# A change to a kernel

A Trainium2 kernel in raw Bass. Each change is traced through the code before it is run; then its result is given, and at the end why.

## The inputs

The reference program's inputs, by name, type and shape:

~~~text
x: float32 [1250, 1024]
src: int32 [20000]
dst: int32 [20000]
edge_weight: float32 [20000]
L0_gnn_wenc: float32 [500, 1024]
L0_gnn_benc: float32 [500]
L0_gnn_wdec: float32 [1024, 500]
L0_gnn_bdec: float32 [1024]
L0_gnn_conv_weight: float32 [500, 500]
L0_gnn_lin_weight: float32 [500, 500]
L0_ffn_rhs: float32 [1024, 1024]
L1_gnn_W1: float32 [1024, 512]
L1_gnn_b1: float32 [512]
L1_gnn_Wg: float32 [4, 1024, 1]
L1_gnn_bg: float32 [4, 1]
L1_ffn_W_r: float32 [1024, 1024]
L1_ffn_W_k: float32 [1024, 1024]
L1_ffn_W_v: float32 [1024, 1024]
L1_ffn_mu_r: float32 [1024]
L1_ffn_mu_k: float32 [1024]
~~~

## The kernel

This version passes the check below. Parts that the changes do not touch are left out, as marked.

~~~python
from contextlib import ExitStack
import concourse.bass as bass
from concourse import mybir
F32 = mybir.dt.float32
BF16 = mybir.dt.bfloat16
F32R = mybir.dt.float32r
I32 = mybir.dt.int32
I16 = mybir.dt.int16
ALU = mybir.AluOpType
ACT = mybir.ActivationFunctionType
AX = mybir.AxisListType
N, D, E = 1250, 1024, 20000
TN = 125
NT = N // TN
CH = E // TN
EMB = 500
MB = EMB // TN
KD = D // 128
H = 512
STEPS = 4
W = 22
NWIN = -(-N // W)
PADN = 1275
HALF = 512
# ... lines 25 to 30 stand in the diff
ACCS = 4
ROW_AT = [5, 2, 1]
STEP_AHEAD = 4
GROUND = 2
INPUT_AT = {1: 8, 5: 9}
TURN_LATE = 2
HI_AT = {16: 0, 18: 1}
LO_AT = {12: 0, 17: 1}
PARTS = 3 * NT
SLOTS = 4
ENC, CONV, LIN = 3 * MB, NT, 3 * MB
LATER = ENC + CONV + LIN
DENSE = ENC * KD + (CONV + LIN) * MB
EARLY = 4
STARTS = 8
ZERO = 1275
POOL_ZEROS = 2
ROOT_ZEROS = [(2, 5), (5, 6), (6, 7)]
ZEROS_AT = {0: (7, 8), 2: (8, 9), 3: (9, 17), 4: (17, 18), 5: (18, 19), 6: (19, 20)}
WEIGH_AT = {7: (0,), 8: (1,), 9: (2, 3)}
XIN = 5
WENC_PARTS = 4
# ... lines 53 to 59 stand in the diff
HN = HT * TN
BLOCKS = 3 * KD
HP = HN + 1
HGROUPS = [(0, 314), (314, 312)]
REAL = [(0, 314), (314, 311)]
OPERAND = [0, 1, 1, 0]
MIX_AT = {5: (0, 1, 2, 3), 6: (4, 5, 6), 7: (7,)}
STORES = [(0, 4), (4, 6), (6, 8)]
ARENA = 52360
ROWS = [(0, 112), (112, TN)]
LANDED = 16 * len(ROWS)
SPLIT = 35744
def group_end(n):
    if n < MB:
        return SPREAD + (KD - SPREAD // MB) * (n + 1)
    return KD * min(n + 1, ENC) + MB * max(n + 1 - ENC, 0)
def dense_at(i):
    if i < SPREAD:
        return i % MB, i // MB
    if i < MB * KD:
        n, k = divmod(i - SPREAD, KD - SPREAD // MB)
        return n, SPREAD // MB + k
    if i < ENC * KD:
        return divmod(i, KD)
    j, k = divmod(i - ENC * KD, MB)
# ... lines 85 to 89 left out
def build(nc, x, src, dst, edge_w, wenc_t, benc, wdec_t, bdec, conv, lin_t, rhs, W1, b1, Wg, bg,
          W_ffn, mu_r, mu_k, out):
    with ExitStack() as ctx:
        def sem(name):
            return ctx.enter_context(nc.semaphore(name))
# ... lines 95 to 99 left out
        def own(name, off, shape, dt=F32R):
            return nc.alloc_sbuf_tensor_at(name, shape, dt, offset=arena_base + 4 * off)
        def aligned(off):
            return -(-off // 8) * 8
        def at(off, n, rows=TN):
            if off + n <= SPLIT:
                return arena_low[0:rows, off:off + n]
            return arena_high[0:rows, off - SPLIT:off - SPLIT + n]
        def tiles(off, a, b, rows=TN):
            return at(off, a * b, rows).rearrange("p (a b) -> p a b", b=b)
        edges = tiles(0, 2 * NT, PADN)
        counts = edges[:, NT:2 * NT, :]
        X = tiles(0, NT, D)
        o_tail = NT * D
        assert PADN >= N + W
        raw2 = [at(o_tail + b * D, D, 128) for b in range(2)]
        xT = [tiles(o_tail + b * D, KD, TN, 128) for b in range(2)]
# ... lines 117 to 123 stand in the diff
        g_lo = own("g_lo", NT * PADN + NT * N // 2, [128, NT, H])
        w1 = tiles(NT * PADN + NT * N // 2 + GROUND * H, KD, H, 128)
        assert GROUND + KD <= NT
# ... lines 127 to 147 stand in the diff
        y = [at(o_e + (2 + b) * D, D) for b in range(2)]
        convw = tiles(o_e, MB, EMB)
        linw = tiles(o_c, MB, EMB)
# ... lines 151 to 161 stand in the diff
        def columns(i, k=1):
            return at(o_f + i * CH, k * CH)
        e_int = columns(0, 2).bitcast(I32).rearrange("p (a c) -> p a c", a=2)
        e_f = columns(2, 2).rearrange("p (a c) -> p a c", a=2)
        e_w = columns(4)
        w_part = columns(5, 3).rearrange("p (a c) -> p a c", a=3)
        src_lo, s0, s1, s2, key0, key = (columns(8 + i) for i in range(6))
        base_i = columns(14).bitcast(I32)
        extremes = at(o_d, 2 * CH).rearrange("p (a c) -> p a c", a=2)
        reduced = at(o_d + 2 * CH, 2 * CH).rearrange("p (a c) -> p a c", a=2)
        as_bf16 = at(o_d + 4 * CH, CH // 2).bitcast(BF16)
        hot_words = 252 + NT * W // 2
        o_hot = [o_e + 3 * D, o_e + 3 * D + hot_words, o_f + 15 * CH, o_f + 15 * CH + hot_words]
        assert len(o_hot) == SLOTS and 2 * hot_words <= D and o_hot[3] + hot_words <= ARENA
        lo_hot = [at(o, 252).bitcast(BF16).rearrange("p (a s) -> p a s", a=4) for o in o_hot]
        win_hot = [at(o + 252, NT * W // 2).bitcast(BF16) for o in o_hot]
        w_raw = [own(f"w_raw{b}", o_tail + b * D, [128, D], F32) for b in range(2)]
        o_xop = [aligned(o_tail + 2 * D), o_a]
        x_hi = [own(f"x_hi{b}", o_xop[b], [128, KD, HP]) for b in range(2)]
        x_lo = [own(f"x_lo{b}", aligned(o_xop[b] + KD * HP), [128, KD, HP]) for b in range(2)]
        o_mixed = aligned(o_xop[0] + 2 * KD * HP)
        mixed = [at(o_mixed + b * HP, HP, 128) for b in range(2)]
        o_w = [aligned(NT * PADN + NT * N // 2 + NT * H), aligned(o_f + 2 * D + 2 * HN - D)]
        w_hi = [own(f"w_hi{b}", aligned(o_e + 2 * D) + b * D, [128, D]) for b in range(2)]
        w_lo = [own(f"w_lo{b}", o_w[b], [128, D]) for b in range(2)]
        xl = tiles(o_c, KD, HN + 1, 128)
        gates = tiles(o_c + KD * (HN + 1), KD, HN, 128)
        o_mixt = o_c + KD * (2 * HN + 1)
        mixt = [at(o_mixt + b * HN, HN, 128) for b in range(2)]
        yl = [at(o_f, D), at(o_f + D, D)] + [at(NT * PADN + i * D, D) for i in range(HT - 2)]
        turn_banks = [(6, 7), (2, 3), (4, 5)]
        assert (HT - 2) * D <= NT * N // 2
        def place(c):
            return c if c < HT else 0
        def banks_of(c):
            return turn_banks[place(c) % 3]
# ... lines 198 to 204 stand in the diff
        ones = sb("ones", [128, 128])
        iota = sb("iota", [128, NT * W], BF16)
        win_start = sb("win_start", [128, NWIN])
        st = sb("st", [128, 2 * 12])
        mv = sb("mv", [128, 2 * 2])
        std = sb("std", [128, 2])
        rstd = sb("rstd", [128, 2])
        warm = sb("warm", [128, 1])
        warm_b = sb("warm_b", [128, 2], BF16)
        eps = sb("eps", [128, 1])
        flag = sb("flag", [128, 4])
        npass_i = sb("npass_i", [128, 1], I32)
        benc_c = sb("benc_c", [128, MB])
# ... lines 218 to 228 left out
        ps = ctx.enter_context(nc.psum_tensor("ps", [128, 8, HALF], F32))
        def bank(i, n=HALF, rows=TN, o=0):
            return ps[0:rows, i, o:o + n]
        def row_bank(k, g, n):
            return bank(5 - (k * len(GROUPS) + g) % 2, n)
        def tanh_slot(p, n):
            return bank(6 + p % 2, n)
        def input_bank(t):
            return 3 if t == NT - 1 else (4, 7)[t % 2]
        def integer_bank(t, h):
            return bank((5 if t % 2 else 0) + h)
        def tile_of(a, t):
            return a[:, bass.ds(t, 1), :].rearrange("p a d -> p (a d)")
        ld_edges, ld_benc, ld_conv, ld_lin, ld_dec = (sem("ld_edges"), sem("ld_benc"), sem("ld_conv"),
                                                        sem("ld_lin"), sem("ld_dec"))
        ld_enc = [sem(f"ld_enc{i}") for i in range(WENC_PARTS)]
        ld_x = [sem(f"ld_x{b}") for b in range(XIN)]
        ld_staged, ld_X = sem("ld_staged"), [sem(f"ld_X{i}") for i in range(NT - STAGED)]
        ld_raw1 = [sem("ld_raw1_0"), sem("ld_raw1_1")]
        ld_raw2 = [sem("ld_raw2_0"), sem("ld_raw2_1")]
        ld_w1, ld_b1, ld_small, ld_bdec = sem("ld_w1"), sem("ld_b1"), sem("ld_small"), sem("ld_bdec")
        ld_wg = [sem("ld_wg0"), sem("ld_wg1")]
        ld_block = [sem("ld_block0"), sem("ld_block1")]
        consts = sem("consts")
        matrices_zero, plain_ready, part01_ready, part2_ready, deg_rows = (
            sem("matrices_zero"), sem("plain_ready"), sem("part01_ready"), sem("part2_ready"), sem("deg_rows"))
        ln_var, ln_std, ln_step, ln_out = sem("ln_var"), sem("ln_std"), sem("ln_step"), sem("ln_out")
        turned, turned_out = sem("turned"), sem("turned_out")
        prep, prep_max, npass_set, window_set = sem("prep"), sem("prep_max"), sem("npass_set"), sem("window_set")
        hot_ready, chunk_sum, chunk_added, edges_done = (sem("hot_ready"), sem("chunk_sum"), sem("chunk_added"),
                                                         sem("edges_done"))
# ... lines 260 to 265 stand in the diff
        q_step, q_rounded, q_turned, q_copied = sem("q_step"), sem("q_rounded"), sem("q_turned"), sem("q_copied")
        int_mm, int_scaled, x2_ready = sem("int_mm"), sem("int_scaled"), sem("x2_ready")
        g0_mm, g0_out, g0_added, dots = sem("g0_mm"), sem("g0_out"), sem("g0_added"), sem("dots")
        bias_set, diag_set, a_row, tanh_out = sem("bias_set"), sem("diag_set"), sem("a_row"), sem("tanh_out")
        m_set, hi_set, lo_set, g_hi_set, g_lo_set = (sem("m_set"), sem("hi_set"), sem("lo_set"), sem("g_hi_set"),
                                                     sem("g_lo_set"))
        slot_free, g_mm, g_out, x3_ready = sem("slot_free"), sem("g_mm"), sem("g_out"), sem("x3_ready")
        mu_set, part_mix, mix_set, x_hi_set, x_lo_set = (sem("mu_set"), sem("part_mix"), sem("mix_set"),
                                                         sem("x_hi_set"), sem("x_lo_set"))
        half_turned, half_copied, col_set = sem("half_turned"), sem("half_copied"), sem("col_set")
        zero_col = sem("zero_col")
        w_hi_set, w_lo_set, block_mm = sem("w_hi_set"), sem("w_lo_set"), sem("block_mm")
        relu_set = sem("relu_set")
# ... lines 279 to 285 left out
        NG = LATER + 3 * MB
        NM = STEPS * PARTS
        part_list = [(g, t0, cnt, s) for g, (t0, cnt) in enumerate(GROUPS) for s in range(NT)]
# ... lines 289 to 293 left out
        def _(sp):
            wenc_k = wenc_t.rearrange("(k p) m -> p k m", p=128)
            for t in range(NT):
# ... lines 297 to 303 left out
                for i in WENC_AT.get(t, ()):
                    k = slice(i * KD // WENC_PARTS, (i + 1) * KD // WENC_PARTS)
# ... lines 306 to 318 left out
            move_rows(sp, wdec, wdec_t.rearrange("(k p) m -> p k m", p=TN), ld_dec)
            sp.wait_ge(edges_done, 1)
            move_rows(sp, bdec_row, bdec.partition_broadcast(TN), ld_bdec)
            for k in range(2, KD):
                sp.wait_ge(rmax, k - 1)
                sp.dma_start(raw1[k % 2], rhs_t[:, k, :]).then_inc(ld_raw1[k % 2], 16)
            sp.wait_ge(counts_set, NT + 1)
            move_rows(sp, x_staged, x_t[:, 0:STAGED, :], ld_staged)
# ... lines 327 to 329 left out
            for k in range(KD):
# ... lines 331 to 333 left out
                if k < NT - STAGED:
                    t = STAGED + k
# ... lines 336 to 356 left out
            def store(half, d0, d1):
                sp.wait_ge(y_out, 2 * (half * KD + d1))
                nodes, columns = slice(half * HT, (half + 1) * HT), slice(d0 * 128, d1 * 128)
                move_rows(sp, out_t[:, nodes, columns], X[:, nodes, columns], stored)
# ... lines 361 to 365 left out
            sp.wait_ge(stored, LANDED * (1 + len(STORES)))
        @block.gpsimd
        def _(pool):
            pool.memset(eps[:], EPS).then_inc(consts, 1)
            pool.memset(ones[:], 1.0).then_inc(consts, 1)
            for i in range(POOL_ZEROS):
                pool.memset(at(i * ZERO, ZERO), 0.0).then_inc(matrices_zero, 1)
# ... lines 373 to 398 left out
            pool.tensor_tensor(deg_sum_rows, counts[:, 0, 0:N], counts[:, 1, 0:N], ALU.add).then_inc(deg_rows, 1)
            for s in range(2, NT):
                pool.wait_ge(deg_rows, s - 1)
                pool.tensor_tensor(deg_sum_rows, deg_sum_rows, counts[:, s, 0:N], ALU.add).then_inc(deg_rows, 1)
            pool.wait_ge(rmax, KD)
            pool.wait_ge(counts_set, 2)
            pool.partition_all_reduce(inv_row, rs_row, 128, bass.bass_isa.ReduceOp.absmax).then_inc(rmax_all, 1)
            def add_bias(t):
                xt = x_staged[:, t, :] if t < STAGED else X[:, t, :]
                pool.tensor_tensor(xt, xt, bdec_row, ALU.add).then_inc(xb_ready, 1)
            pool.wait_ge(ld_bdec, LANDED)
            pool.wait_ge(ld_staged, LANDED)
            for t in range(STAGED):
                add_bias(t)
            pool.wait_ge(rscale, 2)
            for k in range(KD):
                pool.wait_ge(ld_raw2[k % 2], 16 * (k // 2 + 1))
                pool.tensor_tensor(raw2[k % 2], raw2[k % 2], inv_row, ALU.mult).then_inc(rmul, 1)
                if k < NT - STAGED:
                    pool.wait_ge(ld_X[k], LANDED)
                    add_bias(STAGED + k)
# ... lines 420 to 425 left out
            def low_part(k, p):
                m = slice(0, part_list[p][2] * TN)
                pool.wait_ge(hi_set, k * PARTS + p + 1)
                pool.tensor_tensor(m_lo[0:TN, p % RING, m], m_scratch[0:TN, p % RING, m],
                                   m_hi[0:TN, p % RING, m].bitcast(F32), ALU.subtract).then_inc(lo_set, 1)
            def low_weights(i, b):
                pool.wait_ge(w_hi_set, i + 1)
                pool.tensor_tensor(w_lo[b][:], w_raw[b][:], w_hi[b][:].bitcast(F32), ALU.subtract).then_inc(w_lo_set, 1)
# ... lines 434 to 443 left out
            for p in range(PARTS):
# ... lines 445 to 447 left out
                if NT + RING < p <= NT + RING + 4:
                    add_state(p - NT - RING - 1)
# ... lines 450 to 455 left out
        def _(dve):
            ln_steps = [0]
            def variance(xt, b=0):
                s = 12 * b
                dve.bn_stats(st[0:TN, s:s + 6], xt[:, 0:HALF]).then_inc(ln_step, 1)
                dve.bn_stats(st[0:TN, s + 6:s + 12], xt[:, HALF:D]).then_inc(ln_step, 1)
# ... lines 462 to 472 left out
            def normalise(dst_ap, xt, b=0):
                dve.tensor_scalar(dst_ap, xt, mv[0:TN, 2 * b:2 * b + 1], rstd[0:TN, b:b + 1],
                                  ALU.subtract, ALU.mult).then_inc(ln_out, 1)
# ... lines 476 to 480 left out
            def first_variance(t):
                dve.wait_ge(ld_x[t % XIN], LANDED * (t // XIN + 1))
                variance(xin[t % XIN], t % 2)
            def first_norms(t0, t1):
                first_variance(t0)
                for t in range(t0, t1):
# ... lines 487 to 493 left out
            dve.wait_ge(ld_edges, 3 * LANDED)
# ... lines 495 to 503 left out
            for p in range(3):
                then(dve.tensor_copy(as_bf16, rest))
                then(dve.tensor_copy(w_part[:, p, :], as_bf16))
                if p < 2:
                    left = [s0, s1][p]
                    then(dve.tensor_tensor(left, rest, w_part[:, p, :], ALU.subtract))
# ... lines 510 to 527 left out
            def windows_of(c, n):
                dve.reg_load(start_regs[0:n], base_i[0:1, bass.ds(c, n)])
                return [dve.snap(r, min_val=0, max_val=N - 1) for r in start_regs[0:n]]
            def add_chunk(start, b, i, first=False):
# ... lines 532 to 535 left out
                dve.tensor_tensor(window, bank(4 + b, 2 * NT * W).rearrange("p (a w) -> p a w", w=W),
                                  window, ALU.add).then_inc(chunk_added, 1)
            def set_window(j):
# ... lines 539 to 547 left out
                step(dve.tensor_tensor(s0, e_f[:, 1, :], s2, ALU.subtract))
# ... lines 549 to 557 left out
            def other_chunks(j, c0):
                with dve.Fori(c0, CH - SLOTS + 1, SLOTS) as c:
# ... lines 560 to 572 left out
            for c in range(SLOTS - 1, CH + SLOTS - 1):
                if SLOTS <= c < CH:
                    hots(c, c % SLOTS)
                i = c - SLOTS + 1
                if i >= 0:
                    if i % STARTS == 0:
                        starts = windows_of(i, min(STARTS, CH - i))
                    if i == 0:
                        dve.wait_ge(matrices_zero, 2 * NT * PADN // ZERO)
                    add_chunk(starts[i % STARTS], i % SLOTS, i, first=(i == 0))
            dve.wait_ge(chunk_added, CH)
            with dve.If(npass > 1):
                with dve.Fori(1, npass) as j:
                    set_window(j)
# ... lines 587 to 595 stand in the diff
            dve.wait_ge(mm_out, LATER)
            for k in range(KD):
                dve.wait_ge(rabs, k + 1)
                if k == 0:
                    dve.tensor_copy(rs_row, raw1[0]).then_inc(rmax, 1)
                else:
                    dve.wait_ge(rmax, k)
                    dve.tensor_tensor(rs_row, raw1[k % 2], rs_row, ALU.max).then_inc(rmax, 1)
                if k % 3 == 1:
                    hout(k // 3)
            hout(3)
            dve.wait_ge(deg_sum, 1)
            dve.tensor_scalar(deg_c[0:TN, :], bank(4, NT), 1.0, None, ALU.max).then_inc(deg_col, 1)
            dve.wait_ge(deg_root, 1)
            dve.reciprocal(dis_c[0:TN, :], deg_c[0:TN, :]).then_inc(dis_set, 1)
            dve.wait_ge(dis_set, 1)
            dve.tensor_copy(first_counts, counts[:, 0, 0:N]).then_inc(counts_set, 1)
            dve.wait_ge(counts_set, 1)
            dve.tensor_copy(counts16[:, 0, :], first_counts).then_inc(counts_set, 1)
            for t in range(1, NT):
                dve.wait_ge(counts_set, t + 1)
                dve.tensor_copy(counts16[:, t, :], counts[:, t, 0:N]).then_inc(counts_set, 1)
                if t % 3 == 0:
                    hout(3 + t // 3)
            dve.wait_ge(rmax_all, 1)
# ... lines 621 to 628 stand in the diff
                for h in range(2):
                    dve.wait_ge(dec_mm, 2 * t + h + 1)
                    col = slice(h * HALF, (h + 1) * HALF)
                    xb = x_staged[:, t, col] if t < STAGED else xt[:, col]
                    dve.tensor_tensor(xt[:, col], bank(2 * (t % 2) + h), xb, ALU.add).then_inc(dec_out, 1)
                dve.wait_ge(dec_out, 2 * t + 2)
                stats(xt, t + NT)
                if t >= 2:
                    dve.wait_ge(q_rounded, 2 * t - 2)
                normalise(y[t % 2], xt)
                dve.wait_ge(ln_out, t + NT + 1)
                dve.tensor_reduce(amax[0:TN, :], y[t % 2], AX.X, ALU.max,
                                  apply_absolute_value=True).then_inc(q_step, 1)
# ... lines 642 to 646 left out
            def dot_products(gt, k, t):
                for i, (dot, junk) in enumerate(((dot_a, tmp[0]), (dot_b, tmp[1]))):
                    dve.tensor_tensor_reduce(junk, gt, wg_row[k % 2][:, i * H:(i + 1) * H], 1.0, 0.0,
                                             ALU.mult, ALU.add, dot[0:TN, t:t + 1]).then_inc(dots, 1)
            def integer_tile(t):
                if t > 2:
                    dve.wait_ge(dots, 2 * t - 4)
                for h in range(2):
# ... lines 655 to 657 left out
                    dve.scalar_tensor_tensor(tmp[h], integer_bank(t, h), lscale[0:TN, t:t + 1],
                                             rs_row[0:TN, h * HALF:(h + 1) * HALF], ALU.mult,
                                             ALU.mult).then_inc(int_scaled, 1)
                    dve.wait_ge(int_scaled, 2 * t + h + 1)
                    xh = X[:, t, h * HALF:(h + 1) * HALF]
# ... lines 663 to 669 left out
            def input_state(t):
                if t == 0:
                    dve.wait_ge(ld_wg[0], LANDED)
                    dve.wait_ge(ld_b1, LANDED)
                dve.wait_ge(g0_mm, t + 1)
                dve.tensor_tensor(state[:, t, :], bank(input_bank(t)), b1_row, ALU.add).then_inc(g0_out, 1)
# ... lines 676 to 680 left out
            def bias_and_diag(k, t0, cnt):
                dve.wait_ge(dots, 2 * (NT * k + t0 + cnt))
                dve.tensor_scalar(bias_b[0:TN, k * NT + t0:k * NT + t0 + cnt], dot_b[0:TN, t0:t0 + cnt], bg_row[0:TN, k:k + 1], None,
                                  ALU.add).then_inc(bias_set, 1)
                for t in range(t0, t0 + cnt):
                    dve.tensor_scalar(diag[t], ident[0:TN, 0:TN], dot_a[0:TN, t:t + 1], None,
                                      ALU.mult).then_inc(diag_set, 1)
            def matrix_part(k, p):
                g, t0, cnt, s = part_list[p]
                if k or p >= RING:
                    dve.wait_ge(lo_set, k * PARTS + p - RING + 1)
                dve.wait_ge(tanh_out, k * PARTS + p + 1)
                dve.tensor_tensor(m_scratch[0:TN, p % RING, 0:cnt * TN], tanh_slot(p, cnt * TN),
                                  counts16[:, s, t0 * TN:(t0 + cnt) * TN], ALU.mult).then_inc(m_set, 1)
            def low_state(k, t):
                dve.wait_ge(g_hi_set, k * NT + t + 1)
                dve.scalar_tensor_tensor(g_lo[0:TN, t, :], state[:, t, :], dis_c[0:TN, t:t + 1],
                                         g_hi[0:TN, t, :].bitcast(F32), ALU.mult, ALU.subtract).then_inc(g_lo_set, 1)
            def new_state(k, g):
                t0, cnt = GROUPS[g]
                if k == 0 and g == 0:
                    dve.wait_ge(g0_added, NT)
                for t in range(t0, t0 + cnt):
                    if t < t0 + cnt - 1:
# ... lines 705 to 707 left out
                    dve.scalar_tensor_tensor(state[:, t, :], bank(t % ACCS), dis_c[0:TN, t:t + 1], state[:, t, :],
# ... lines 709 to 713 left out
            def next_inputs(k, g):
                t0, cnt = GROUPS[g]
                if k + 1 < STEPS:
                    dve.wait_ge(ld_wg[(k + 1) % 2], LANDED * ((k + 1) // 2 + 1))
                    for t in range(t0, t0 + cnt):
                        next_dots(k, t)
                    bias_and_diag(k + 1, t0, cnt)
# ... lines 721 to 741 left out
            for k in range(STEPS):
                for p in range(0 if k else GROUND + 2, PARTS):
# ... lines 744 to 754 left out
                    if p == NT + RING - 1:
                        new_state(k, 0)
                        next_inputs(k, 0)
                    if p == 2 * NT + RING - 1:
# ... lines 759 to 773 left out
            def low_mix(m):
                k, b = m % KD, OPERAND[m // KD]
                dve.wait_ge(x_hi_set, m + 1)
                dve.tensor_tensor(x_lo[b][:, k, :], mixed[m % 2], x_hi[b][:, k, :].bitcast(F32),
                                  ALU.subtract).then_inc(x_lo_set, 1)
            def low_act(j):
                d, (c0, cn), b = j // 2 % KD, HGROUPS[j % 2], j // (2 * KD)
                dve.wait_ge(act_hi_set, j + 1)
                dve.tensor_tensor(x_lo[b][:, d, c0:c0 + cn], mixed[j % 2][:, 0:cn],
                                  x_hi[b][:, d, c0:c0 + cn].bitcast(F32), ALU.subtract).then_inc(act_lo_set, 1)
            def add_back(n):
                half, d = divmod(n, KD)
                dve.wait_ge(turned_back, n + 1)
                col = slice(d * 128, (d + 1) * 128)
                for t0, cnt, b in ((0, 4, 4), (4, HT - 4, 5)):
                    xt = X[:, half * HT + t0:half * HT + t0 + cnt, col]
                    dve.tensor_tensor(xt, xt, bank(b, cnt * 128).rearrange("p (t f) -> p t f", t=cnt),
# ... lines 791 to 805 left out
            for half in range(HALVES):
# ... lines 807 to 821 left out
                for d in range(KD):
# ... lines 823 to 831 left out
                    for g, (c0, cn) in enumerate(REAL):
# ... lines 833 to 837 left out
                        dve.tensor_tensor(prod[n % 2][:, c0:c0 + cn], bank(2 * (d % 2) + g, cn, 128),
                                          gates[:, d, c0:c0 + cn], ALU.mult).then_inc(prod_set, 1)
# ... lines 840 to 843 left out
        def _(act):
# ... lines 845 to 848 left out
            def zero(i0, i1):
                for i in range(i0, i1):
                    act.activation(at(i * ZERO, ZERO), ones[0:TN, 0:1].to_broadcast([TN, ZERO]), ACT.Copy,
# ... lines 852 to 855 left out
            def turned_copy(t, half, b):
                act.wait_ge(turned, 2 * t + half + 1)
                act.activation(xlnT[:, 4 * half:4 * half + 4, t * TN:(t + 1) * TN],
                               bank(b, 4 * TN, 128).rearrange("p (k n) -> p k n", k=4),
                               ACT.Copy).then_inc(turned_out, 1)
            def weigh(c, b, i):
                act.wait_ge(plain_ready, i + 1)
                for p in range(2):
                    last = act.activation(lo_hot[b][:, p, 0:TN], lo_hot[b][:, 3, 0:TN], ACT.Copy,
                                          scale=w_part[:, p, bass.ds(c, 1)])
                last.then_inc(part01_ready, 1)
            def group_out(n):
                act.wait_ge(mm, n + 1)
                if n < ENC:
                    c0, cn = COLS[n // MB]
                    m = n % MB
                    act.activation(hT[:, m, c0:c0 + cn], bank(n % 4, cn), ACT.Sigmoid,
                                   bias=benc_c[0:TN, m:m + 1]).then_inc(mm_out, 1)
                elif n < ENC + CONV:
# ... lines 875 to 881 stand in the diff
            for t in range(NT):
                if t + 1 < NT and t + 1 != EARLY:
                    root(t + 1, (t + 1) % 2)
                if t == 0:
                    zero(*ROOT_ZEROS[2])
                for half in range(2):
                    turned_copy(t, half, (4 if t >= EARLY else 0) + 2 * (t % 2) + half)
                zero(*ZEROS_AT.get(t, (0, 0)))
                for c in WEIGH_AT.get(t, ()):
                    weigh(c, c, c)
                if t + 1 == EARLY:
                    root(EARLY)
            act.wait_ge(ld_benc, 16)
# ... lines 895 to 899 left out
                    n += 1
            while n < LATER:
                group_out(n)
                n += 1
            act.wait_ge(npass_set, 1)
            npass = act.value_load(npass_i[0:1, 0:1], min_val=1, max_val=NWIN)
            with act.If(npass > 1):
                with act.Fori(1, npass) as j:
                    with act.Fori(0, CH - SLOTS + 1, SLOTS) as c:
                        for b in range(SLOTS):
                            weigh(c + b, b, j * CH + c + b)
            for k in range(KD):
                act.wait_ge(ld_raw1[k % 2], 16 * (k // 2 + 1))
# ... lines 913 to 918 stand in the diff
                act.activation(y[b], y[b], ACT.Identity, bias=magic[0:TN, 0:1],
                               scale=linv[0:TN, t:t + 1]).then_inc(q_rounded, 1)
                act.wait_ge(q_rounded, 2 * t + 1)
                if t >= 2:
                    act.wait_ge(q_turned, t - 1)
                act.activation(qtile[b], y[b], ACT.Identity, bias=magic[0:TN, 1:2]).then_inc(q_rounded, 1)
            def round_rhs(k):
                act.wait_ge(rmul, k + 1)
                act.activation(raw2[k % 2], raw2[k % 2], ACT.Identity, bias=magic[:, 0:1]).then_inc(rround, 1)
                act.wait_ge(rround, k + 1)
                act.activation(qR[:, k, :], raw2[k % 2], ACT.Identity, bias=magic[:, 1:2]).then_inc(rq, 1)
            def q_copy(t):
                act.wait_ge(q_turned, t + 1)
                turned_q = ps[:, 4, :].bitcast(BF16)[:, 0:KD * 126].rearrange("p (k n) -> p k n", k=KD)
                act.activation(qT[:, t, :, :], turned_q[:, :, 0:TN], ACT.Copy).then_inc(q_copied, 1)
# ... lines 934 to 943 left out
            def x_copy(t):
                for half in range(2):
# ... lines 946 to 948 left out
                    act.activation(xT[t % 2][:, 4 * half:4 * half + 4, :],
                                   bank(2 + half, 4 * TN, 128).rearrange("p (k n) -> p k n", k=4),
                                   ACT.Copy).then_inc(turned_out, 1)
# ... lines 952 to 960 left out
            def high_weights(i):
# ... lines 962 to 964 left out
                act.activation(w_hi[i % 2][:], w_raw[i % 2][:], ACT.Copy).then_inc(w_hi_set, 1)
            def high_part(k, p, first):
                m = slice(0, part_list[p][2] * TN)
                if p >= RING or not first:
                    act.wait_ge(slot_free, k * PARTS + p - RING + 1)
                act.wait_ge(m_set, k * PARTS + p + 1)
                act.activation(m_hi[0:TN, p % RING, m], m_scratch[0:TN, p % RING, m], ACT.Copy).then_inc(hi_set, 1)
            def high_state(k, s, first):
# ... lines 973 to 977 left out
                act.activation(g_hi[0:TN, s, :], state[:, s, :], ACT.Copy,
                               scale=dis_c[0:TN, s:s + 1]).then_inc(g_hi_set, 1)
            def step(k, first):
                for p, (g, t0, cnt, s) in enumerate(part_list):
                    if g == 0:
                        if not first or s >= AHEAD:
                            high_state(k, s, first)
                        for i, (first_source, _) in enumerate(GROUPS):
# ... lines 986 to 993 left out
                    act.activation(tanh_slot(p, cnt * TN), row_bank(k, g, cnt * TN), ACT.Tanh,
# ... lines 995 to 1005 left out
            def half_copy(c):
                j = c % HT
                for i in range(2):
                    act.wait_ge(half_turned, 2 * c + i + 1)
                    act.activation(xl[:, 4 * i:4 * i + 4, 1 + j * TN:1 + (j + 1) * TN],
                                   bank(banks_of(c)[i], 4 * TN, 128).rearrange("p (k n) -> p k n", k=4),
                                   ACT.Copy).then_inc(half_copied, 1)
            def mix_term(m):
# ... lines 1014 to 1016 left out
                act.activation(mixt[m % 2], xl[:, k, 0:HN], ACT.Copy,
                               scale=mu[:, 2 + which, k:k + 1]).then_inc(part_mix, 1)
            def high_mix(m):
                k, b = m % KD, OPERAND[m // KD]
                act.wait_ge(mix_set, m + 1)
                act.activation(x_hi[b][:, k, :], mixed[m % 2], ACT.Copy).then_inc(x_hi_set, 1)
# ... lines 1023 to 1037 left out
            for half in range(HALVES):
                base = half * BLOCKS
                for d in range(KD):
# ... lines 1041 to 1049 left out
                    for g, (c0, cn) in enumerate(REAL):
                        act.wait_ge(block_mm, 2 * (base + d) + g + 1)
                        act.activation(gates[:, d, c0:c0 + cn], bank(2 * (d % 2) + g, cn, 128),
                                       ACT.Sigmoid).then_inc(gate_set, 1)
                first = half * 2 * KD
                def high_act(j):
                    d, (c0, cn) = j // 2 % KD, HGROUPS[j % 2]
                    act.wait_ge(act_set, j + 1)
                    act.activation(x_hi[half][:, d, c0:c0 + cn], mixed[j % 2][:, 0:cn],
                                   ACT.Copy).then_inc(act_hi_set, 1)
                for j in range(first, first + 2 * KD):
# ... lines 1061 to 1067 left out
                    cn = HGROUPS[j % 2][1]
                    act.activation(mixed[j % 2][:, 0:cn], bank(j % 4, cn, 128), ACT.Relu).then_inc(relu_set, 1)
# ... lines 1070 to 1072 left out
                for d in range(KD):
# ... lines 1074 to 1077 left out
                    if half == 0:
                        if d == 0:
                            act.wait_ge(mix_set, 2 * KD)
                            act.activation(xl[:, :, 0], xl[:, :, HN], ACT.Copy).then_inc(col_set, 1)
# ... lines 1082 to 1090 left out
        def _(pe):
            def turn(tile, banks, done):
                for half in range(2):
                    for k in range(4):
                        f = 4 * half + k
                        t = pe.transpose(bank(banks[half], TN, 128, k * TN), tile[:, f * 128:(f + 1) * 128],
# ... lines 1097 to 1099 left out
            def chunk_product(b, i):
# ... lines 1101 to 1103 left out
                for p in range(3):
                    pe.matmul(bank(4 + b, NT * W), lo_hot[b][:, p, 0:TN], win_hot[b],
                              start=(p == 0), stop=(p == 2), skip_group_check=True)
                pe.matmul(bank(4 + b, NT * W, TN, NT * W), lo_hot[b][:, 3, 0:TN], win_hot[b],
                          start=False, stop=True, skip_group_check=True).then_inc(chunk_sum, 1)
            def dense_product(i):
                n, k = dense_at(i)
                if n < ENC:
                    c0, cn = COLS[n // MB]
                    m = n % MB
                    if n == 0 and k % (KD // WENC_PARTS) == 0:
                        pe.wait_ge(ld_enc[k * WENC_PARTS // KD], 16)
                    if k == 0 and m == 0:
                        pe.wait_ge(turned_out, 2 * tiles_for(c0 + cn))
                    if k == 0 and n >= 4:
                        pe.wait_ge(mm_out, n - 3)
                    last = pe.matmul(bank(n % 4, cn), wenc[:, k, m * TN:(m + 1) * TN],
                                     xlnT[:, k, c0:c0 + cn], start=(k == 0), stop=(k == KD - 1))
                    if k == KD - 1:
                        last.then_inc(mm, 1)
                else:
                    j = n - ENC
                    if j == 0 and k == 0:
                        pe.wait_ge(ld_conv, LANDED)
                        pe.wait_ge(mm_out, ENC)
                    elif k == 0:
                        pe.wait_ge(mm_out, n - 3)
                    if j < CONV:
                        last = pe.matmul(bank(n % 4, EMB), hT[:, k, j * TN:(j + 1) * TN], convw[:, k, :],
                                         start=(k == 0), stop=(k == MB - 1))
                    else:
# ... lines 1135 to 1141 stand in the diff
                        last.then_inc(mm, 1)
            for t in range(NT):
                pe.wait_ge(ln_out, t + 1)
                if t >= 2 and t != EARLY and t != EARLY + 1:
                    pe.wait_ge(turned_out, 2 * t - 2)
                b = (4 if t >= EARLY else 0) + 2 * (t % 2)
                turn(first_y[t % 2], (b, b + 1), turned)
                for i in range(*BESIDE.get(t, (0, 0))):
                    dense_product(i)
            for c in range(CH):
                if c >= SLOTS:
                    pe.wait_ge(chunk_added, c - SLOTS + 1)
                elif c % 2 == 0:
# ... lines 1155 to 1160 left out
            with pe.If(npass > 1):
                with pe.Fori(1, npass) as j:
                    with pe.Fori(0, CH - SLOTS + 1, SLOTS) as c:
                        for b in range(SLOTS):
                            pe.wait_ge(chunk_added, j * CH + c + b - SLOTS + 1)
                            chunk_product(b, j * CH + c + b)
            def degrees():
                pe.wait_ge(deg_rows, NT - 1)
                for t in range(NT):
                    last = pe.matmul(bank(4, 1, TN, t), deg_sum_rows[:, t * TN:(t + 1) * TN], ones[0:TN, 0:1],
                                     start=True, stop=True, skip_group_check=True)
                last.then_inc(deg_sum, 1)
            pe.wait_ge(edges_done, 1)
# ... lines 1174 to 1180 stand in the diff
                    last = pe.matmul(bank(a % 4, cn), h2[:, s, m * TN:(m + 1) * TN], edges[:, s, c0:c0 + cn],
                                     start=(s == 0), stop=(s == NT - 1))
                last.then_inc(mm, 1)
                if a == 3:
                    degrees()
            def turn_q(t):
                pe.wait_ge(q_rounded, 2 * t + 2)
                if t:
                    pe.wait_ge(q_copied, t)
                for f in range(KD):
# ... lines 1191 to 1205 stand in the diff
            def integer_product(t):
                pe.wait_ge(q_copied, t + 1)
                if t >= 2:
                    pe.wait_ge(int_scaled, 2 * t - 2)
                for h in range(2):
                    for k in range(KD):
                        lhs = qT[:, bass.ds(t, 1), k, :].rearrange("p t n -> p (t n)")
                        last = pe.matmul(integer_bank(t, h), lhs, qR[:, k, h * HALF:(h + 1) * HALF],
                                         start=(k == 0), stop=(k == KD - 1))
                    last.then_inc(int_mm, 1)
            def graph_input(t):
                pe.wait_ge(turned_out, 2 * NT + 2 * t + 2)
                if t >= 2:
                    pe.wait_ge(g0_out, t - 1)
                for k in range(KD):
                    last = pe.matmul(bank(input_bank(t)), xT[t % 2][:, k, :], w1[:, k, :],
                                     start=(k == 0), stop=(k == KD - 1))
                last.then_inc(g0_mm, 1)
# ... lines 1224 to 1243 left out
            def target_row(k, g):
                t0, cnt = GROUPS[g]
                pe.wait_ge(diag_set, k * NT + t0 + cnt)
# ... lines 1247 to 1253 left out
                for d in range(cnt):
                    last = pe.matmul(row_bank(k, g, HALF)[:, d * TN:(d + 1) * TN], ones[0:TN, 0:TN], diag[t0 + d],
                                     start=True, stop=True, skip_group_check=True)
                last.then_inc(a_row, 1)
# ... lines 1258 to 1261 left out
            def sum_order(k, g):
                cnt = GROUPS[g][1]
                first = [(0, (d + 2) % cnt) for d in range(cnt)] if g == 0 and k else [(0, d) for d in range(cnt)]
                middle = [(s, d) for s in range(1, NT - LATE) for d in range(cnt)]
                return first + middle + [(s, d) for d in range(cnt) for s in range(NT - LATE, NT)]
# ... lines 1267 to 1270 left out
            def group_sums(k, g):
                t0, cnt = GROUPS[g]
                seen = set()
                for s, d in sum_order(k, g):
                    slot = (g * NT + s) % RING
                    t = t0 + d
# ... lines 1277 to 1285 left out
                    elif s == 0 and t == ACCS - 1:
                        pe.wait_ge(g0_out, NT)
                    m = slice(d * TN, (d + 1) * TN)
                    for i, (lhs, rhs_s) in enumerate(((m_hi, g_hi), (m_hi, g_lo), (m_lo, g_hi))):
                        last = pe.matmul(bank(t % ACCS), lhs[0:TN, slot, m], rhs_s[0:TN, s, :],
                                         start=(s == 0 and i == 0), stop=(s == NT - 1 and i == 2))
                    if d == (1 if s == 0 and g == 0 and k else cnt - 1):
                        last.then_inc(slot_free, 1)
                    elif s == NT - 1:
                        last.then_inc(g_mm, 1)
# ... lines 1296 to 1303 left out
            def block(i, b, operand, bank_free, ready):
                pe.wait_ge(w_lo_set, i + 1)
                for g, (c0, cn) in enumerate(HGROUPS):
                    pe.wait_ge(*bank_free(g))
                    for k in range(KD):
                        if ready:
                            pe.wait_ge(*ready(k, g))
                        w = slice(k * 128, (k + 1) * 128)
                        for j, (lhs, rhs_s) in enumerate(((w_hi, x_hi), (w_hi, x_lo), (w_lo, x_hi))):
                            last = pe.matmul(bank(2 * b + g, cn, 128), lhs[b][:, w],
                                             rhs_s[operand][:, k, c0:c0 + cn],
                                             start=(k == 0 and j == 0), stop=(k == KD - 1 and j == 2))
                    last.then_inc(block_mm, 1)
            def blocks(base, operand, out, count, before, ready, between=None):
                for d in range(2):
                    block(base + d, d, operand, lambda g: before(d, g), ready if d == 0 else None)
                    if d == 0 and between is not None:
# ... lines 1321 to 1324 left out
            def turn_back(n):
# ... lines 1326 to 1328 left out
                for t in range(HT):
                    last = pe.transpose(bank(4 + t // 4, 128, TN, (t % 4) * 128),
                                        prod[n % 2][:, t * TN:(t + 1) * TN], ident[:, :])
                last.then_inc(turned_back, 1)
# ... lines 1333 to 1358 left out
def kernel(x, src, dst, edge_weight, L0_gnn_wenc, L0_gnn_benc, L0_gnn_wdec, L0_gnn_bdec, L0_gnn_conv_weight,
# ... lines 1360 to 1384 left out
    args["out"] = nc.dram_tensor("out_x", (N, D), F32, kind="ExternalOutput").ap()
# ... lines 1386 to 1388 left out
~~~

## The check

Each version is built for the chip and then run in the instruction-level simulator with its race detector on. The run must end, and the outputs must be finite and agree with the reference within bounds. A version can fail by a data race, a semaphore race, a deadlock, NaN or inf, wrong values, a read of memory that it has not written, or a refusal by the build. The simulator fills memory that was never written with NaN and refuses most reads of bytes that still belong to an earlier tile.

## Change 1, to the kernel above

~~~diff
--- before.py
+++ after.py
@@ -25,6 +25,8 @@
 MAGIC = float(3 << 22)
 EPS = 1e-5
 COLS = [(0, 418), (418, 416), (834, 416)]
+TILES = [(0, 4), (4, 4), (8, 2)]
+NODES = [(t0 * TN, cnt * TN) for t0, cnt in TILES]
 RING = 5
 AHEAD = 2
 LATE = 2
@@ -53,7 +55,7 @@
 WENC_AT = {3: (0, 1), 4: (2,), 5: (3,)}
 BESIDE = {3: (0, 16), 5: (16, 20), 7: (20, 24)}
 SPREAD = 24
-STAGED = 5
+STAGED = 3
 GROUPS = [(0, 4), (4, 4), (8, 2)]
 HALVES = 2
 HT = NT // HALVES
@@ -117,7 +119,7 @@
         o_a = aligned(2 * NT * PADN)
         xlnT = tiles(o_a, KD, N, 128)
         h2 = tiles(o_a, NT, EMB)
-        qT = at(o_a, NT * KD * TN // 2, 128).bitcast(BF16).rearrange("p (t k n) -> p t k n", t=NT, k=KD)
+        qR = at(o_a, KD * D // 2, 128).bitcast(BF16).rearrange("p (k n) -> p k n", k=KD)
         counts16 = at(NT * PADN, NT * N // 2).bitcast(I16).rearrange("p (s n) -> p s n", n=N)
         x_staged = tiles(NT * PADN + NT * N // 2, STAGED, D)
         assert NT * PADN + NT * N // 2 + STAGED * D <= o_a
@@ -127,21 +129,22 @@
         g_hi = own("g_hi", o_a, [128, NT, H])
         o_b = aligned(o_a + NT * H)
         houtT = tiles(o_b, MB, N)
+        hout_lo = own("hout_lo", o_b, [128, MB, N])
         state = own("state", o_b, [128, NT, H], F32)[0:TN]
         o_c = aligned(o_b + NT * H)
         assert o_c == SPLIT
         wenc = tiles(o_c, KD, EMB, 128)
         wdec = tiles(o_c, MB, D)
+        wdec_lo = own("wdec_lo", o_c, [128, MB, D])
         m_scratch = own("m_scratch", o_c, [128, RING, 4 * TN], F32)
         o_hi = aligned(o_c + RING * 4 * TN)
         o_lo = aligned(o_hi + RING * 4 * TN)
         m_hi = own("m_hi", o_hi, [128, RING, 4 * TN])
         m_lo = own("m_lo", o_lo, [128, RING, 4 * TN])
         o_d = o_c + KD * H
-        o_diag = o_d + KD * D // 2
-        diag = [at((o_diag if t < KD else o_lo + RING * 4 * TN - KD * TN) + t * TN, TN) for t in range(NT)]
         hT = tiles(o_d, MB, N)
-        qR = at(o_d, KD * D // 2, 128).bitcast(BF16).rearrange("p (k n) -> p k n", k=KD)
+        hout_hi = own("hout_hi", o_d, [128, NT, MB, TN])
+        qT = at(o_d, NT * KD * TN // 2, 128).bitcast(BF16).rearrange("p (t k n) -> p t k n", t=NT, k=KD)
         o_e = aligned(o_d + NT * H)
         xin = [at(o, D) for o in (o_e, o_e + D, o_e + 2 * D, o_d + D, o_d + 2 * D)]
         first_y = [at(o_d + b * D, D) for b in (3, 4)]
@@ -151,11 +154,15 @@
         raw1 = [at(o_e + b * D, D, 128) for b in range(2)]
         qtile = [at(o_e + b * D // 2, D // 2).bitcast(BF16) for b in range(2)]
         b1_row = at(o_e, H)
+        o_wdec = [NT * PADN + NT * N // 2 + (STAGED + k) * D for k in range(MB - 1)] + [o_e + D]
+        wdec_hi = [own(f"wdec_hi{k}", o, [128, D]) for k, o in enumerate(o_wdec)]
+        assert o_wdec[MB - 2] + D <= o_a
         tmp = [at(o_e + D + b * H, H) for b in range(2)]
         o_f = aligned(o_e + 4 * D)
         bdec_row = at(o_f, D)
         rs_row = at(o_f + D, D, 128)
         inv_row = at(o_f + 2 * D, D, 128)
+        diag = [at((o_f + 2 * D if t < KD else o_lo + RING * 4 * TN - KD * TN) + t * TN, TN) for t in range(NT)]
         wg_row = [at(o_f + b * D, D) for b in range(2)]
         deg_sum_rows = at(o_f + 2 * D, N)
         first_counts = at(o_f + 2 * D, N // 2).bitcast(I16)
@@ -198,7 +205,7 @@
         prod = [at(o_f + D + b * HN, HN, 128) for b in range(2)]
         assert o_mixed + 2 * HP <= o_w[0] and o_w[0] + D <= o_a
         assert o_xop[1] + 2 * KD * HP <= SPLIT and o_mixt + 2 * HN <= o_e + 2 * D
-        assert o_lo + RING * 4 * TN + (NT - KD) * TN <= o_diag and o_diag + KD * TN <= o_e
+        assert o_lo + RING * 4 * TN + (NT - KD) * TN <= o_e and KD * TN <= D
         assert aligned(o_e + 2 * D) + 2 * D <= o_f and o_w[1] + D <= ARENA
         ident = sb("ident", [128, 128])
         identb = sb("identb", [128, 128], BF16)
@@ -260,6 +267,8 @@
         deg_sum, deg_col, deg_root, dis_set = sem("deg_sum"), sem("deg_col"), sem("deg_root"), sem("dis_set")
         counts_set = sem("counts_set")
         mm, mm_out, hout_set = sem("mm"), sem("mm_out"), sem("hout_set")
+        hout_hi_set, hout_lo_set, wdec_hi_set, wdec_lo_set = (sem("hout_hi_set"), sem("hout_lo_set"),
+                                                              sem("wdec_hi_set"), sem("wdec_lo_set"))
         dec_mm, dec_out, xb_ready = sem("dec_mm"), sem("dec_out"), sem("xb_ready")
         rabs, rmax, rmax_all, rscale, rmul, rround, rq = (sem("rabs"), sem("rmax"), sem("rmax_all"), sem("rscale"), sem("rmul"),
                                                     sem("rround"), sem("rq"))
@@ -587,9 +596,21 @@
                     first_chunks(j)
                     other_chunks(j, SLOTS)
             dve.memset(flag[0:TN, 0:1], 0.0).then_inc(edges_done, 1)
+            def low_hout(a):
+                m, i = divmod(a, 3)
+                t0, cnt = TILES[i]
+                dve.wait_ge(hout_hi_set, a + 1)
+                nodes = slice(t0 * TN, (t0 + cnt) * TN)
+                dve.tensor_tensor(hout_lo[0:TN, m, nodes].rearrange("p (t n) -> p t n", n=TN),
+                                  houtT[:, m, nodes].rearrange("p (t n) -> p t n", n=TN),
+                                  hout_hi[0:TN, t0:t0 + cnt, m, :].bitcast(F32), ALU.subtract).then_inc(hout_lo_set, 1)
+            def low_wdec(k):
+                dve.wait_ge(wdec_hi_set, k + 1)
+                dve.tensor_tensor(wdec_lo[0:TN, k, :], wdec[:, k, :], wdec_hi[k][0:TN, :].bitcast(F32),
+                                  ALU.subtract).then_inc(wdec_lo_set, 1)
             def hout(a):
                 m, i = divmod(a, 3)
-                c0, cn = COLS[i]
+                c0, cn = NODES[i]
                 dve.wait_ge(mm, LATER + a + 1)
                 part = houtT[:, m, c0:c0 + cn]
                 dve.tensor_tensor(part, bank(a % 4, cn), part, ALU.add).then_inc(hout_set, 1)
@@ -621,8 +642,13 @@
             dve.tensor_scalar(rs_row, inv_row, 1e-12, 1.0 / 127.0, ALU.max, ALU.mult).then_inc(rscale, 1)
             dve.wait_ge(rscale, 1)
             dve.reciprocal(inv_row, rs_row).then_inc(rscale, 1)
+            for a in range(7):
+                low_hout(a)
             for a in range(7, 3 * MB):
                 hout(a)
+                if a - 7 < MB:
+                    low_wdec(a - 7)
+                low_hout(a)
             for t in range(NT):
                 xt = X[:, t, :]
                 dve.wait_ge(xb_ready, t + 1)
@@ -875,7 +901,7 @@
                     act.activation(h2[:, n - ENC, :], bank(n % 4, EMB), ACT.Copy).then_inc(mm_out, 1)
                 else:
                     i, m = divmod(n - ENC - CONV, MB)
-                    c0, cn = COLS[i]
+                    c0, cn = NODES[i]
                     act.activation(houtT[:, m, c0:c0 + cn], bank(n % 4, cn), ACT.Copy).then_inc(mm_out, 1)
             root(0)
             zero(*ROOT_ZEROS[1])
@@ -913,6 +939,25 @@
                 act.activation(raw1[k % 2], raw1[k % 2], ACT.Abs).then_inc(rabs, 1)
             act.wait_ge(deg_col, 1)
             act.activation(deg_c[0:TN, :], deg_c[0:TN, :], ACT.Sqrt).then_inc(deg_root, 1)
+            def high_hout(a):
+                m, i = divmod(a, 3)
+                t0, cnt = TILES[i]
+                act.wait_ge(hout_set, a + 1)
+                act.activation(hout_hi[0:TN, t0:t0 + cnt, m, :],
+                               houtT[:, m, t0 * TN:(t0 + cnt) * TN].rearrange("p (t n) -> p t n", n=TN),
+                               ACT.Copy).then_inc(hout_hi_set, 1)
+            def high_wdec(k):
+                if k == 0:
+                    act.wait_ge(ld_dec, LANDED)
+                    act.wait_ge(counts_set, NT + 1)
+                    act.wait_ge(rmax, KD)
+                act.activation(wdec_hi[k][0:TN, :], wdec[:, k, :], ACT.Copy).then_inc(wdec_hi_set, 1)
+            for a in range(7):
+                high_hout(a)
+            for k in range(MB):
+                high_wdec(k)
+            for a in range(7, 3 * MB):
+                high_hout(a)
             def round_tile(t):
                 b = t % 2
                 act.wait_ge(q_step, 3 * t + 3)
@@ -1135,7 +1180,7 @@
                         if j == CONV and k == 0:
                             pe.wait_ge(ld_lin, LANDED)
                         g, m = divmod(j - CONV, MB)
-                        c0, cn = COLS[g]
+                        c0, cn = NODES[g]
                         last = pe.matmul(bank(n % 4, cn), linw[:, k, m * TN:(m + 1) * TN], hT[:, k, c0:c0 + cn],
                                          start=(k == 0), stop=(k == MB - 1))
                     if k == MB - 1:
@@ -1174,7 +1219,7 @@
             pe.wait_ge(mm_out, LATER)
             for a in range(3 * MB):
                 m, i = divmod(a, 3)
-                c0, cn = COLS[i]
+                c0, cn = NODES[i]
                 if a >= 4:
                     pe.wait_ge(hout_set, a - 3)
                 for s in range(NT):
@@ -1191,15 +1236,23 @@
                     last = pe.transpose(ps[:, 4, :].bitcast(BF16)[:, f * 126:f * 126 + TN],
                                         qtile[t % 2][:, f * 128:(f + 1) * 128], identb[0:TN, 0:TN])
                 last.then_inc(q_turned, 1)
-            pe.wait_ge(ld_dec, LANDED)
-            pe.wait_ge(hout_set, 3 * MB)
+            pe.wait_ge(wdec_lo_set, MB)
             for t in range(NT):
+                for i, (first_tile, _) in enumerate(TILES):
+                    if t == first_tile:
+                        pe.wait_ge(hout_lo_set, 3 * (MB - 1) + i + 1)
                 for h in range(2):
                     if t >= 2:
                         pe.wait_ge(dec_out, 2 * (t - 2) + h + 1)
+                    else:
+                        pe.wait_ge(hout_set, 3 * MB - 3 + 2 * t + h)
+                    col = slice(h * HALF, (h + 1) * HALF)
                     for k in range(MB):
-                        last = pe.matmul(bank(2 * (t % 2) + h), houtT[:, k, t * TN:(t + 1) * TN],
-                                         wdec[:, k, h * HALF:(h + 1) * HALF], start=(k == 0), stop=(k == MB - 1))
+                        high, low = hout_hi[0:TN, t, k, :], hout_lo[0:TN, k, t * TN:(t + 1) * TN]
+                        w_high, w_low = wdec_hi[k][0:TN, col], wdec_lo[0:TN, k, col]
+                        for j, (lhs, rhs_k) in enumerate(((high, w_high), (high, w_low), (low, w_high))):
+                            last = pe.matmul(bank(2 * (t % 2) + h), lhs, rhs_k,
+                                             start=(k == 0 and j == 0), stop=(k == MB - 1 and j == 2))
                     last.then_inc(dec_mm, 1)
                 if t >= TURN_LATE:
                     turn_q(t - TURN_LATE)
~~~

### Trace

**Step 1, hunks in order.**
- `TILES`, `NODES`: node groups of 4, 4 and 2 tiles, columns (0,500), (500,500), (1000,250).
- `STAGED` 5 to 3: size of `x_staged`, length of `ld_X`, Pool's `add_bias` split.
- `qR` moves to `o_a`, `qT` to `o_d`.
- New `hout_lo` over `houtT`, `wdec_lo` over `wdec`, `hout_hi` at `o_d`.
- New `wdec_hi`: three rows behind `x_staged`, one at `o_e + D`.
- `diag[0..7]` moves to `o_f + 2 * D`; assertion altered.
- Four new semaphores.
- DVE: `low_hout`, `low_wdec`, `hout` by `NODES`, new call order.
- ACT: lin output by `NODES`, `high_hout`, `high_wdec`.
- PE: lin and graph products by `NODES`; decoder made of three products, with new waits.

**Step 2, layout in words.**
`o_a` = 25504, `o_b` = 30624, `o_c` = 35744, `o_d` = 39840, `o_e` = 44960, `o_f` = 49056.
`x_staged` is 19000..22072. `wdec_hi[0..2]` start at 22072, 23096 and 24120 and end at 25144, below `o_a`. `wdec_hi[3]` is 45984..47008.
`hout_hi` and `qT` each take 5000 words, 39840..44840. `hout_lo` ends at 35624, below `o_b` + 5120 = 35744. `wdec_lo` ends at 39840, exactly `o_d`.
`diag[7]` ends at 49056+2048+1000 = 52104, below 52360. For `diag[8..9]`, the assertion reads 40752+2500+250 = 43502 <= 44960, and 1000 <= 1024. All assertions hold.

**Step 3, operand legality.**
Do 500 columns fit a bank? 500 fp32 are 2000 bytes of 2048. Per the Trainium skill's PSUM page, one matmul output stays in one bank of 512 fp32; the decoder writes exactly 512.
The decoder's stationary is [125, 125] F32R at an odd word offset, the same form as `lhs[0:TN, slot, m]` in `group_sums`. Its moving operand is 512 wide like `rhs_s[0:TN, s, :]`. The new bases are all multiples of 8 words. The high copy and the subtraction from a `.bitcast(F32)` match `m_hi`/`m_lo`. All new elementwise operands are in SBUF, starting at partition 0.

**Step 4, does the new chain deadlock?**
Before the low parts, DVE has run `hout` 0,1,2 (k = 1,4,7), 3, then 4,5,6 (t = 3,6,9), so `hout_set` is 7. ACT's `high_hout(0..6)` needs at most 7.
`high_wdec(0)` wants `counts_set` 11, which is 1+1+9, and `rmax` 8; both come from DVE before `low_hout(0)`.
DVE then does `hout(7)` (`hout_set` 8), `low_wdec(0)`, `low_hout(7)`. ACT's `high_hout(7)` wants 8. The last trip, a = 11, needs `hout_set` 12 and `hout_hi_set` 12. PE's product 11 wants `hout_set` 8, reached earlier. `wdec_lo_set` reaches 4 at a = 10. No cycle.

**Step 5, do the narrower decoder waits cover banks and data?**
At t=0, h=0, PE waits `hout_set` >= 9: bank 0 was last read by `hout(8)`. For (0,1), (1,0) and (1,1) the waits are 10, 11 and 12, for banks 1, 2 and 3 and a = 9, 10, 11. Exact.
For data, t=0 waits `hout_lo_set` >= 10, which is m=3, i=0 (a = 9), with all smaller m done. t=4 waits for 11, t=8 for 12. Each low increment follows the high one, so `hout_hi` is covered too. The removed `ld_dec` wait now stands in `high_wdec(0)` and reaches PE through `wdec_hi_set` and `wdec_lo_set`.

**Step 6, in-place halves.**
`low_hout(a)` overwrites `houtT` part a only after `hout_hi_set` >= a+1, and `high_hout` read it after `hout_set` >= a+1. DVE's own read after write is therefore closed by semaphores through ACT. `low_wdec` does likewise. The subtraction writes the same elements it reads. The sum of three products drops only low times low.

**Step 7, older owners of the new bytes.**
`hout_hi` lies on `hT`, whose last PE reads precede `mm_out` >= `LATER` and every `hout_set`. `wdec_hi[0..2]` lies on `counts`: `counts_set` 11 covers DVE's copies, and `deg_col`, awaited by ACT earlier, covers Pool's sum. `wdec_hi[3]` lies on `raw1[1]`, closed by `rmax` 8.
`qR` lies on `h2`: ACT's `high_hout(11)` waits for `hout_set` 12 before any `round_rhs`.

**Step 8, later owners.**
Can `q_copy(t)` overwrite `hout_hi` tile t too early? Both occupy 39840+500t..+500. PE issues `turn_q(t)` after decoder tile t; matmuls complete in program order per the skill's TensorE page, and `q_copy` waits for `q_turned`. Closed.
`tmp` covers `wdec_hi[3]`; DVE writes it from the integer products, which PE issues after the decoder loop. `qtile` and `y` miss it.
`w1`, 20024..24120, covers `wdec_hi[0]` and `wdec_hi[1]`, which PE reads until tile 9. Is its load late enough? Its wait is in left-out SP lines. A wait scaled by `STAGED` would be too early; one for all decoder tiles would do. Not decidable here.
`g_hi[0]` now lies on part of `qR`, read by all ten integer products. The old `qR` lay under `m_lo` slot 0, so part 0 already had to follow them; whether the first two `high_state` calls do is unseen.

**Step 9, `diag` on `inv_row`.**
Pool's last read of `inv_row` precedes `rmul` 8, hence `qR`, the integer products and the dots. `w_lo[1]` starts at `o_f`+2274 and overlaps `diag[1..7]`. `LO_AT` gives 17 for weight 1; if that is a part of the last step, target rows of groups 0 and 1 have already reached tanh. The guarding lines are left out.

**Step 10, `STAGED` = 3.**
`ld_X` has 7 entries, k = 0..6 < 8. Tile 9 needs `rmul` 7, so raw2 row 6, which needs buffer 0 freed by row 4. The ACT interleaving is unseen; with rows rounded beside tiles of like number, row 4 precedes tile 9.

**Step 11, weighing.**
Every printed new dependency closes. The riskiest new access is PE's read of `wdec_hi[0..1]` until tile 9, with `w1` due on those bytes; its closing line is not printed. Among printed ones it is `qT` over `hout_hi`, closed by `act.wait_ge(q_turned, t + 1)`. The forecast is a pass; a data race from an early `w1` load or an early `g_hi` write is the main alternative.

Verdict before the run: it passes the check (chance of passing: 71 in 100).

### Result

The version passed the check. It also gave the right result on a Trainium2 chip.

## Why change 1 passed

A near version failed with a data race:

~~~text
PsumBankConflict: PSUM bank conflict (core 0): PE WRITE(ps) and the earlier DVE READ(ps) both use PSUM bank 3, partitions 0-31, and nothing orders them: the earlier instruction is DVE instruction #613 and engine PE is only synchronized with DVE instructions through #611.
Prior Instruction I-3009 : DVE TensorTensor wait:S[mm]>=46 out=[dt.float32@arena_low_set+35374:[[35744, 125], [1, 250]]] in=[dt.float32@ps_set+1536:[[4096, 125], [1, 250]], dt.float32@arena_low_set+35374:[[35744, 125], [1, 250]]] op=AluOpType.add  update:S[hout_set]++1
[cut]
~~~

From that version to this one:

~~~diff
--- before.py
+++ after.py
@@ -1245,12 +1245,12 @@
                     if t >= 2:
                         pe.wait_ge(dec_out, 2 * (t - 2) + h + 1)
-                    elif t == 0:
-                        pe.wait_ge(hout_set, 3 * MB - 3 + h)
+                    else:
+                        pe.wait_ge(hout_set, 3 * MB - 3 + 2 * t + h)
                     col = slice(h * HALF, (h + 1) * HALF)
                     for k in range(MB):
                         high, low = hout_hi[0:TN, t, k, :], hout_lo[0:TN, k, t * TN:(t + 1) * TN]
-                        for j, (lhs, rhs_k) in enumerate(((high, wdec_hi[k]), (high, None), (low, wdec_hi[k]))):
-                            moving = wdec_lo[0:TN, k, col] if rhs_k is None else rhs_k[0:TN, col]
-                            last = pe.matmul(bank(2 * (t % 2) + h), lhs, moving,
+                        w_high, w_low = wdec_hi[k][0:TN, col], wdec_lo[0:TN, k, col]
+                        for j, (lhs, rhs_k) in enumerate(((high, w_high), (high, w_low), (low, w_high))):
+                            last = pe.matmul(bank(2 * (t % 2) + h), lhs, rhs_k,
                                              start=(k == 0 and j == 0), stop=(k == MB - 1 and j == 2))
                     last.then_inc(dec_mm, 1)
~~~

The easiest place to break is the decoder's first write into bank 3. The last graph product, a = 11, sits in `bank(a % 4, cn)`, bank 3, until DVE's `hout(11)` adds it. The decoder takes that bank at t = 1, h = 1 through `bank(2 * (t % 2) + h)`. `pe.wait_ge(hout_set, 3 * MB - 3 + 2 * t + h)` asks there for 12, the increment of `hout(11)`.

The near version waited on `hout_set` only at t = 0, for 9 and 10. Its message names a DVE add with `wait:S[mm]>=46`; `LATER` is 34, so 34 + 11 + 1 gives a = 11. Input `ps_set+1536` is bank 3, and 35374 = 30624 + 3·1250 + 1000. DVE order is `hout(10)`, `low_wdec(3)`, `low_hout(10)`, `hout(11)`, so with #613 as `hout(11)`, #611 is likely `low_wdec(3)`, reached through `pe.wait_ge(wdec_lo_set, MB)`. That wait already covers `hout(8)` to `hout(10)`, banks 0 to 2; only bank 3 was open.

The deciding rule is the message's: PE's write and an unordered DVE read share a bank and partitions. The PSUM page says such an overlap in one bank and quadrant is a collision error on the chip.

The trace in hindsight. The forecast was right. Step 5 decided it, with the waits 9, 10, 11 and 12 matched to banks 0 to 3. It did not note that `wdec_lo_set` >= 4 already implies the first three, leaving 12 as the one that matters for the banks.

Step 9 is false in "`w_lo[1]` starts at `o_f`+2274": 49056 + 2274 = 51330 is rounded up to 51336, so `o_f` + 2280. The overlap with `diag[1..7]` stands.

Steps 8, 9 and 10 rested partly on left-out lines: the `w1` load, the first `g_hi` writes, the `diag` guard and the ACT interleaving. So did the place of the integer products in step 8. The clean run reports no race on any of them, without showing which line orders them.

To carry over. When a wait for all earlier evacuations is split into per-bank waits, match every first reuse of each PSUM bank, up to the last bank, to the increment of its last reader, and count what other waits on the same engine already imply.
